# A change to a kernel

A Trainium2 kernel in raw Bass. Each change is traced through the code before it is run; then its result is given, and at the end why.

## The inputs

From the reference program:

~~~python
kernel_name = 'mk_sandwich_d1_jaxref_r8_2fe901'
~~~

The reference program's inputs, by name, type and shape:

~~~text
L0_attn_x: float32 [1, 2048, 128]
L0_attn_Wq: float32 [128, 128]
L0_attn_Wk: float32 [128, 128]
L0_attn_Wv: float32 [128, 128]
L0_attn_gq: float32 [8]
L0_attn_gk: float32 [8]
L0_attn_Wo: float32 [128, 128]
L0_attn_bo: float32 [128]
L0_attn_ln_w: float32 [128]
L0_attn_ln_b: float32 [128]
L0_ffn_ln_gamma: float32 [128]
L0_ffn_ln_beta: float32 [128]
L0_ffn_router_w: float32 [128, 8]
L0_ffn_gate_up_w: float32 [8, 128, 1024]
L0_ffn_down_w: float32 [8, 512, 128]
L0_ffn_shared_gate_up_w: float32 [128, 256]
L0_ffn_shared_down_w: float32 [128, 128]
~~~

## The kernel

This version passes the check below. Parts that the changes do not touch are left out, as marked.

~~~python
from contextlib import ExitStack
import concourse.bass as bass
from concourse import mybir
P = 128
T = 2048
D = 128
H = 16
HD = D // H
SLOTS = 4
G = 4
NG = H // G
TB = 512
SUB = TB // P
NB = T // TB
ST = T // P
E = 8
F = 512
FC = F // P
NQKV = 3 * D + H
NT = 15
NU = NT + 1
WE = 2 * F + FC * D
GS, DS = 3, 5
ROUNDS = NG * ST
LAG = 3
THRESH, SHARP, EPS, NORM_EPS = 0.29514, 15.0, 1e-5, 1e-12
QK_SCALE = 64.0
RSQRT_MAGIC = 1597463007.0
# ... lines 29 to 34 left out
ALU = mybir.AluOpType
ACT = mybir.ActivationFunctionType
AX_X = mybir.AxisListType.X
LOW_SLOT, HIGH_AGAIN, LOW_AGAIN = (1, 2), (2, 1), (3, 3)
C_ID, C_MA, C_MB, C_IO = 0, P, 2 * P, 3 * P
C_FULL, C_UPTO, C_TILE = C_IO + E, C_IO + E + SUB, C_IO + E + SUB + E * E
V_LNW, V_LNB, V_GAM, V_BET, V_GQ, V_GK, V_BO = 0, 1, 2, 3, 4, 5, 5 + HD
V_GROW, V_BROW = V_BO + D, V_BO + 2 * D
NCONST, NVEC = C_TILE + NT, 5 + HD + 3 * D
K_IDENT, K_UNDER, K_ONES = 0, P, 2 * P
S_X, S_W, S_D, S_HI, S_LO, S_SIG, S_PROD, S_OUT, S_GAM, S_BET, S_RX = range(11)
X_TOP, HID_BITS = 14, 22
OUT_ROUND, TURN_ROUND, ROUTE_ROUND, RANK_ROUND = 1, 8, 9, 11
FINISH_ROUNDS = (37, 38, 40, 41, 43, 44, 46)
FIRST_PART, LAST_PART = 23, 60
CARRIED = (5, 12, 13, 14, 15, 16, 17, 18, 19, 20)
SPLIT_SHARED_ROUND = 13
SHARED_PARTS = {0: 21, 1: 21, 2: 22}
PROJECT_ROUND = LAST_PART + 1
GATE_ROUNDS = (ST - 1, 2 * ST - 1, 3 * ST - 1, LAST_PART)
MAX_ROUND, BOUND_ROUND, SCALE_ROUND, SPLIT_ROUND = 17, 26, 29, 33
PROLOGUE = [("tokens", 0), ("project", 0), ("square", 0), ("tokens", 1), ("project", 1), ("high", 0),
            ("square", 1), ("turn", 0), ("tokens", 2), ("rounds", 1), ("high", 1), ("project", 2),
            ("square", 2), ("turn", 1), ("tokens", 3), ("rounds", 1), ("high", 2), ("project", 3), ("rounds", 1),
            ("square", 3), ("turn", 2), ("rounds", 2), ("high", 3), ("rounds", 3), ("turn", 3)]
WIDE_FROM = 9
def score_pair(n):
    return (n - 2 * WIDE_FROM) % 3 if n >= 2 * WIDE_FROM else n % 2
def scores_before(n):
    return max([m + 1 for m in range(max(n - 40, 0), n) if score_pair(m) == score_pair(n)], default=0)
PARTS = [(u, part) for u in range(1, NU) for part in (0, 1, 2)] + [(u, 1) for u in range(NU, NU + LAG)]
CARRIED_PARTS = PARTS[LAST_PART + 1 - FIRST_PART:]
def parts_in(i, k):
    parts = [(i - 1, *CARRIED_PARTS[n])
             for n, at in enumerate(CARRIED) if at == k and i > 1]
    parts += [(i, 0, part) for part, at in SHARED_PARTS.items() if at == k]
    if FIRST_PART <= k <= LAST_PART:
        parts.append((i, *PARTS[k - FIRST_PART]))
    return parts if i > 0 else []
def build(nc, x, wqkv, vecs, consts, ident16, wo, router, gu, down, out):
    ctx = ExitStack()
    with ctx:
        def sb(name, shape, dt=F32):
            return ctx.enter_context(nc.sbuf_tensor(name, shape, dt))
        def sem(name):
            return ctx.enter_context(nc.semaphore(name))
# ... lines 81 to 152 left out
        def gu_in(e):
            return work[:, e * WE:e * WE + (2 * F if e < E else 2 * P)]
        def down_in(e):
            return work[:, e * WE + 2 * F:(e + 1) * WE] if e < E else work[:, e * WE + 2 * P:e * WE + 3 * P]
# ... lines 157 to 162 left out
        NQK = 2 * SUB * H
        with ExitStack() as pro_ctx:
            def scratch(name, shape, dt=F32):
                return pro_ctx.enter_context(nc.sbuf_tensor(name, shape, dt))
# ... lines 167 to 184 left out
        q_dram = nc.dram_tensor("q_dram", (NB, P, NG, TB), F16).ap()
        gu_dram = nc.dram_tensor("gu_dram", (E, P, 4 * F), F16).ap()
        dn_dram = nc.dram_tensor("dn_dram", (E, P, 2 * FC * D), F16).ap()
        bound_dram = nc.dram_tensor("bound_dram", (P * 3,), F32).ap()
        xs_dram = nc.dram_tensor("xs_dram", (NT * P, 2 * D), F16).ap()
        ys_dram = [nc.dram_tensor(f"ys_dram{n}", (NT * P, D), F32).ap() for n in (0, 1)]
        S = ctx.enter_context(nc.psum_tensor("S", [P, G, TB], F32))
        AV = ctx.enter_context(nc.psum_tensor("AV", [P, TB], F32))
        GB = ctx.enter_context(nc.psum_tensor("GB", [P, TB], F32))
        UO = ctx.enter_context(nc.psum_tensor("UO", [P, 2, TB], F32))
        UB, OB = UO[:, 0, :], UO[:, 1, :]
        ident = const_sb[:, C_ID:C_ID + P]
        iota = const_sb[:, C_IO:C_IO + E]
        def col(n):
            return vec_sb[:, n:n + 1]
# ... lines 200 to 243 left out
        vg_ready = sem("vg_ready")
        qk_tr = sem("qk_tr")
        qk_copied = sem("qk_copied")
        q_saved = sem("q_saved")
        act_warm = sem("act_warm")
        q_staged = [sem(f"q_staged{g}") for g in range(NG)]
# ... lines 250 to 275 left out
        def late(i):
            return i == NB
        def gate_bank(i, u):
            return S[:, 0, :] if late(i) and u % 2 else GB[:]
        def up_bank(i, u):
            return (S[:, 1, :] if u % 2 else UB) if late(i) else GB[:]
        def shared_bank(i):
            return UB if late(i) else GB[:]
        def y_bank(i, u):
            return ((OB if u % 2 else AV[:]) if late(i) or (i == NB - 1 and u >= NU - LAG) else GB[:])[:, 0:D]
        def tile_bank(i, t):
            return S[:, 2 + t % 2, :].bitcast(F16)[:, 0:2 * P] if late(i) else GB[:].bitcast(F16)[:, (2 + t % 2) * 2 * P:(3 + t % 2) * 2 * P]
        def high_by_act(i, u):
            return late(i) or i == NB - 1 and u >= NU - 2
        def place_of(i, t, ring, loaded, more, extra, first):
            if late(i) and first <= t < first + len(more):
                return more[t - first], extra[t - first], 16
            m = (i - 1) * NT + (t - len(more) if late(i) and t >= first else t)
            return ring[:, m % len(loaded), :], loaded[m % len(loaded)], (m // len(loaded) + 1) * 16
        def reader_of(i, t, depth, more, first):
            if late(i) and first <= t < first + len(more):
                return 0
            v = (t - len(more) if late(i) and t >= first else t) - depth
            if v < 0:
                i, v = i - 1, v + NT
            elif late(i) and v >= first:
                v += len(more)
            return (i - 1) * NU + v + 2 if i > 0 else 0
        def gu_place(i, t):
            return place_of(i, t, gu_ring, gu_loaded, gu_more, gu_extra, 1)
        def dn_place(i, t):
            return place_of(i, t, dn_ring, dn_loaded, dn_more, dn_extra, 0)
        def turned_with(u):
            return (0, 1) if u == 0 else tuple(range(u + 1, min(u + 2, NT)))
        def turned_until(u):
            return min(u + 2, NT)
        def tile_group(t):
            return 0 if t < 2 else 1 if t < 8 else 2
        def scale(n):
            return scl[:, n:n + 1]
        def score_banks(i, k, half):
            pair = score_pair(2 * (i * ROUNDS + k) + half)
            return UO[:] if pair == 2 else S[:, 2 * pair:2 * pair + 2, :]
        def turned_bank(b, n):
            dst = (q_out if b else qT[:]) if n < 2 else kT[:, :, b * TB:(b + 1) * TB]
            return dst[:, 2 * (n % 2):2 * (n % 2) + 2, :], (UB, OB)[n % 2].bitcast(F16).rearrange("p (g t) -> p g t", g=2)
# ... lines 322 to 334 left out
            def __init__(self, eng, s, base):
                self.eng, self.s, self.base, self.n = eng, s, base, 0
            def count(self, ins):
                self.n += 1
                ins.then_inc(self.s, 1)
            def after(self, n):
                self.eng.wait_ge(self.s, self.base + n)
            def __call__(self, ins, alone=False):
                self.count(ins)
                self.eng.wait_ge(self.s, self.base + self.n)
                if alone:
                    self.eng.memset(pause[:], 0.0)
        def wait(eng, s, value):
            if not isinstance(value, int) or value > 0:
                eng.wait_ge(s, value)
        block = ctx.enter_context(nc.Block())
        @block.sync
        def _(sp):
# ... lines 353 to 363 left out
            for b in range(NB):
                sp.wait_ge(qk_copied, 4 * b + 2)
                sp.dma_start(q_dram[b], q_out if b else qT[:]).then_inc(q_saved, 16)
            def stage(i, g):
                sp.wait_ge(gateb_mm, i * NG + g + 1)
                sp.wait_ge(score_mm, 2 * (i * ROUNDS + (g + 1) * ST))
                sp.dma_start(qT[:, g, :], q_dram[i + 1, :, g, :]).then_inc(q_staged[g], 16)
            def residual(i):
                wait(sp, out_ready, i - 2)
                sp.dma_start(x1[i % 2], x[:, (i - 1) * SUB:i * SUB, :]).then_inc(in_x1, 16)
            def save_weights(e):
                sp.wait_ge(weights_split, e + 1)
                sp.dma_start(gu_dram[e], gu_ring[:, e % GS, :]).then_inc(weights_saved[e % GS], 16)
                sp.dma_start(dn_dram[e], dn_ring[:, e % GS, :]).then_inc(weights_saved[e % GS], 16)
            def load_weights(i, t):
                e = sp.value_load(tile_e[0:1, i % 2, t:t + 1], min_val=0, max_val=E - 1)
                if late(i) and t == 0:
                    sp.wait_ge(av_mm, NB * ROUNDS)
                wait(sp, up_mm, reader_of(i, t, GS, gu_more, 1))
                to, loaded, _ = gu_place(i, t)
                sp.dma_start(to, gu_dram[bass.ds(e, 1)].rearrange("o p n -> p (o n)")).then_inc(loaded, 16)
                wait(sp, down_mm, reader_of(i, t, DS, dn_more, 0))
                to, loaded, _ = dn_place(i, t)
                sp.dma_start(to, dn_dram[bass.ds(e, 1)].rearrange("o p n -> p (o n)")).then_inc(loaded, 16)
            def load_tiles(i, n):
                t0, t1 = ((0, 2), (2, 8), (8, NT))[n]
                if n == 0:
                    sp.wait_ge(scattered, i * 2 * SUB * 16)
                    wait(sp, tile_mm, (i - 1) * NT)
                sp.dma_start(xg[:, t0:t1, :], xs_dram[t0 * P:t1 * P, :].rearrange("(n p) d -> p n d", p=P)).then_inc(tiles_in[n], 16)
            def save_y(i, t):
                if t == 0:
                    wait(sp, y_gathered[i % 2], (i - 1) // 2 * 2 * SUB * 16)
                sp.wait_ge(y_ready, (i - 1) * NU + t + 2)
                sp.dma_start(ys_dram[i % 2][t * P:(t + 1) * P, :], y_out[:, t, :]).then_inc(y_saved, 16)
            def save_result(i):
                sp.wait_ge(out_ready, i)
                sp.dma_start(out[:, (i - 1) * SUB:i * SUB, :], result).then_inc(out_saved, 16)
            def experts(i, attention):
# ... lines 403 to 429 left out
                for t in range(3, NT):
                    while attention and (staged + 1) * ST < FIRST_PART + 3 * (t - 3) + 2:
                        stage(i, staged)
                        staged += 1
                    load_weights(i, t)
                    if t >= 6:
                        save_y(i, t - 6)
                    if t == 11 and 1 < i < NB:
                        save_result(i - 1)
                save_y(i, NT - 6)
                for g in range(staged, NG if attention else 0):
                    stage(i, g)
            sp.wait_ge(q_saved, 16 * NB)
            stage(0, 0)
            sp.wait_ge(bound_ready, 1)
            sp.dma_start(bound_dram.rearrange("(p n) -> p n", n=3), bound[:]).then_inc(bound_saved, 16)
            sp.wait_ge(bound_saved, 16)
            sp.dma_start(bounds[:], bound_dram.partition_broadcast(P)).then_inc(in_bounds, 16)
            stage(0, 1)
            for e in range(E):
                save_weights(e)
            stage(0, 2)
            sp.wait_ge(weights_split, E + 1)
            residual(1)
            stage(0, 3)
            for n in range(GS):
                sp.wait_ge(weights_saved[n], len(range(n, E, GS)) * 32)
            for i in range(1, NB + 1):
                experts(i, i < NB - 1)
                if i < NB:
                    residual(i + 1)
            save_result(NB - 1)
            save_result(NB)
            sp.wait_ge(out_saved, 16 * (NB + 1))
            for g in range(NG):
                sp.wait_ge(q_staged[g], (NB - 1) * 16)
        @block.gpsimd
        def _(pool):
            nc.gpsimd.memset(gu_ring[:].rearrange("p n d -> p (n d)")[:, 0:NT * 2 * D], 0.0).then_inc(cleared, 1)
            for b in range(NB):
                for done, src, dst in ((hi_ready, (0, 0), HIGH_AGAIN), (lo_ready, LOW_SLOT, LOW_AGAIN)):
                    for w in (0, 1):
                        pool.wait_ge(done, b * 2 + w + 1)
                        nc.gpsimd.tensor_scalar(split[:, w, :, dst[w], :], split[:, w, :, src[w], :], 1.0, 0.0,
                                                ALU.mult, ALU.add).then_inc(repeated, 1)
            def scatter(i, pairs):
                if pairs[0] == 0:
                    pool.wait_ge(slot_ready, i)
                    pool.wait_ge(row_ready, i * 2)
                    if i == 1:
                        pool.wait_ge(xs_cleared, 16)
                    for n in range(3):
                        wait(pool, tiles_in[n], (i - 1) * 16)
                for n in pairs:
                    nc.gpsimd.indirect_dma_start(
                        xs_dram, bass.IndirectOffsetOnAxis(ap=slot[:, i % 2, n:n + 1], axis=0),
                        xrow[:, n % SUB, :], None).then_inc(scattered, 16)
            def gather(i, pairs):
                if pairs[0] == 0:
                    pool.wait_ge(y_saved, i * NT * 16)
                    if i == 1:
                        pool.wait_ge(q_saved, NB * 16)
                    if not late(i):
                        wait(pool, out_ready, i - 1)
                for n in pairs:
                    nc.gpsimd.indirect_dma_start(
                        (y_last if late(i) else y_tok)[:, n // SUB, n % SUB, :], None, ys_dram[i % 2],
                        bass.IndirectOffsetOnAxis(ap=slot[:, i % 2, n:n + 1], axis=0)).then_inc(y_gathered[i % 2], 16)
            def product(i, u):
                n = (i - 1) * NU + u
                pool.wait_ge(prod_ready, n + 1)
                pool.wait_ge(sg_ready, n + 1)
                if n >= 2:
                    pool.wait_ge(hid_split, n - 1)
                nc.gpsimd.tensor_tensor(hid[u % 2], prod[u % 2], sg[u % 2], ALU.mult).then_inc(hid_ready, 1)
            for i in range(1, NB + 1):
                if i == 1:
                    scatter(i, range(8))
                elif late(i):
                    scatter(i, range(8))
                    product(i - 1, NU - 2)
                    product(i - 1, NU - 1)
                else:
                    scatter(i, (0, 1, 2, 3))
                    product(i - 1, NU - 2)
                    scatter(i, (4, 5, 6, 7))
                    product(i - 1, NU - 1)
                for u in range(NU if late(i) else NU - 2):
                    product(i, u)
                    if late(i) and 1 <= u <= 2 * SUB:
                        gather(i - 1, (u - 1,))
                    elif 1 < i < NB and 1 <= u <= SUB:
                        gather(i - 1, (2 * u - 2, 2 * u - 1))
            gather(NB, range(8))
        @block.scalar
        def _(act):
            for dst, src in ((const_sb, consts), (vec_sb, vecs), (id16, ident16)):
                act.dma_start(dst[:], src).then_inc(in_const, 16)
            act.wait_ge(setup, 1)
            nc.scalar.activation(twt[:, 0, 0, 0:1], sig_bias[:], ACT.Sigmoid).then_inc(act_warm, 1)
            def transposed(b):
                act.wait_ge(hT_mm, b + 1)
                wait(act, qkv_mm, b * SUB)
                nc.scalar.activation(hT, UB, ACT.Copy).then_inc(hT_ready, 1)
            def project(b):
                if b >= 2:
                    act.wait_ge(lo_ready, 2 * b - 2)
                for j in range(SUB):
                    act.wait_ge(qkv_mm, b * SUB + j + 1)
                    nc.scalar.activation(raw[b % 2][:, j, :], (GB, OB)[j % 2][:, 0:NQKV], ACT.Copy).then_inc(raw_ready, 1)
            def square(b):
                act.wait_ge(raw_ready, b * SUB + SUB)
                nc.scalar.activation(sq.rearrange("p (s n) d -> p s n d", s=SUB), heads[b % 2], ACT.Square).then_inc(sq_ready, 1)
            def high_parts(b):
                act.wait_ge(unit_ready, b + 1)
                for w in (0, 1):
                    nc.scalar.activation(split[:, w, :, 0, :].rearrange("p (s h) d -> p s h d", s=SUB),
                                         heads[b % 2][:, :, w * H:(w + 1) * H, :], ACT.Copy).then_inc(hi_ready, 1)
            def turn(b):
                for n in range(4):
                    if n == 0 and b >= 2:
                        act.wait_ge(q_saved, b * 16)
                    act.wait_ge(qk_tr, b * 4 + n + 1)
                    nc.scalar.activation(*turned_bank(b, n), ACT.Copy).then_inc(qk_copied, 1)
            def silu(i, c):
                n = (i - 1) * NU + c
                act.wait_ge(gate_clipped, n + 1)
                if n >= 2:
                    act.wait_ge(hid_ready, n - 1)
                nc.scalar.activation(sg[c % 2], gate_c[c % 2], ACT.Sigmoid, scale=scale(S_SIG)).then_inc(sg_ready, 1)
            def tile_copied(i, t):
                act.wait_ge(tile_mm, (i - 1) * NT + t + 1)
                act.wait_ge(up_mm, (i - 1) * NU + t - 1 if t >= 3 else (i - 2) * NU + t + NT - 1)
                nc.scalar.activation(xT[:, t % 3, :], tile_bank(i, t), ACT.Copy).then_inc(tile_turned, 1)
            def hidden_high(i, c):
                n = (i - 1) * NU + c
                act.wait_ge(hid_ready, n + 1)
                if n >= LAG:
                    act.wait_ge(down_mm, n - LAG + 1)
                nc.scalar.activation(hid_hi[:, n % LAG], hid[c % 2], ACT.Copy).then_inc(hid_high, 1)
            def top_weights(i):
                act.wait_ge(diff_ready, i)
                nc.scalar.activation(twt[:, i % 2, 0, :], tdiff[:], ACT.Sigmoid, scale=-1.0).then_inc(twt_ready, 1)
                nc.scalar.activation(twt[:, i % 2, 1, :], tdiff[:], ACT.Sigmoid).then_inc(twt_ready, 1)
            def sigmoids(i, k):
                for half in (0, 1):
                    act.wait_ge(score_mm, i * 2 * ROUNDS + 2 * k + half + 1)
                    nc.scalar.activation(
                        res[:, k % 2, 2 * half:2 * half + 2, :].rearrange("p h t -> p (h t)"),
                        score_banks(i, k, half).rearrange("p h t -> p (h t)"), ACT.Sigmoid,
                        bias=-SHARP * THRESH, scale=SHARP / (QK_SCALE * QK_SCALE)).then_inc(sig_done, 1)
            def rounds(i, experts, first=0):
                for k in range(first, ROUNDS):
                    sigmoids(i, k)
                    if experts:
                        if k == ROUTE_ROUND:
                            top_weights(i)
                        for j, u, part in parts_in(i, k):
                            if part == 0:
                                silu(j, u)
            done = 0
            for what, b in PROLOGUE:
                if what == "rounds":
                    for k in range(done, done + b):
                        sigmoids(0, k)
                    done += b
                else:
                    if (what, b) == ("turn", NB - 1):
                        continue
                    {"tokens": transposed, "project": project, "square": square, "high": high_parts, "turn": turn}[what](b)
            rounds(0, False, done)
            for i in range(1, NB):
                rounds(i, True)
            top_weights(NB)
            for u, part in CARRIED_PARTS:
                if part == 0:
                    silu(NB - 1, u)
            for u in range(NU + 1):
                if u < NU:
                    silu(NB, u)
                if u == 0:
                    hidden_high(NB - 1, NU - 2)
                    hidden_high(NB - 1, NU - 1)
                for t in turned_with(u):
                    tile_copied(NB, t)
                if u > 0:
                    hidden_high(NB, u - 1)
        @block.tensor
        def _(pe):
            pe.wait_ge(in_qkv, 16)
            pe.wait_ge(in_const, 3 * 16)
            def turn_hidden(b, turned):
                pe.wait_ge(h_ready, b * SUB + SUB)
                wait(pe, qk_copied, 4 * turned)
                wait(pe, hT_ready, b)
                for j in range(SUB):
                    mm = nc.tensor.transpose(UB[:, j * P:(j + 1) * P], tok[:, j, :], ident)
                mm.then_inc(hT_mm, 1)
            def project_qkv(b, turned):
                pe.wait_ge(hT_ready, b + 1)
                if b == 0:
                    pe.wait_ge(setup, 4)
                wait(pe, qk_copied, 4 * turned)
                for j in range(SUB):
                    wait(pe, raw_ready, max(b * SUB + j - 1, 0))
                    bank, h, n = (GB, OB)[j % 2], hT[:, j * P:(j + 1) * P], 2 * D + H
                    nc.tensor.matmul(bank[:, 0:n], lnb_all[:], w_qkv[:, 0:n], start=True, stop=False)
                    nc.tensor.matmul(bank[:, 0:n], h, w_scaled[:], start=False, stop=True)
                    nc.tensor.matmul(bank[:, n:NQKV], h, w_qkv[:, n:NQKV], start=True, stop=True).then_inc(qkv_mm, 1)
            def turn_qk(b, projected, tokens):
                pe.wait_ge(raw_ready, projected * SUB)
                pe.wait_ge(hT_ready, tokens)
                pe.wait_ge(hi_ready, b * 2 + 2)
                for n in range(4):
                    pe.wait_ge(lo_ready, b * 2 + n // 2 + 1)
                    pe.wait_ge(repeated, b * 4 + n // 2 + 3)
                    if n >= 2:
                        pe.wait_ge(qk_copied, b * 4 + n - 1)
                    bank = (UB, OB)[n % 2][:].bitcast(F16)
                    for gg in (0, 1):
                        for j in range(SUB):
                            first = j * H + (2 * (n % 2) + gg) * G
                            mm = nc.tensor.transpose(
                                bank[:, gg * TB + j * P:gg * TB + (j + 1) * P],
                                split[:, n // 2, first:first + G, :, :].rearrange("p n s d -> p (n s d)"), id16[:, K_IDENT:K_IDENT + P])
                    mm.then_inc(qk_tr, 1)
            def scores(i, k):
                g, s = k // ST, k % ST
                if i == 0:
                    pe.wait_ge(qk_copied, 4 * (s // SUB + 1))
                elif s == 0:
                    pe.wait_ge(q_staged[g], i * 16)
                for j in range(G):
                    if j % 2 == 0:
                        wait(pe, sig_done, scores_before(2 * (i * ROUNDS + k) + j // 2))
                        if (i, k, j) == (0, WIDE_FROM, 0):
                            pe.wait_ge(qk_copied, 4 * NB)
                        banks = score_banks(i, k, j // 2)
                    r = slice(32 * j, 32 * j + 32)
                    mm = nc.tensor.matmul(banks[:, j % 2, :], kT[r, g, s * P:(s + 1) * P], qT[r, g, :], start=True, stop=True)
                    if j % 2 == 1:
                        mm.then_inc(score_mm, 1)
            def values(i, k):
                g, s = k // ST, k % ST
                if s == 0:
                    wait(pe, coll_ready, i * NG + g)
                if i == 0:
                    pe.wait_ge(vg_ready, s // SUB + 1)
                for j in range(G):
                    if j % 2 == 0:
                        pe.wait_ge(sig_done, i * 2 * ROUNDS + 2 * k + j // 2 + 1)
                    mm = nc.tensor.matmul(AV[32 * j:32 * j + HD, :], vg[:, s, G * g + j, :], res[:, k % 2, j, :],
                                          start=s == 0, stop=s == ST - 1)
                mm.then_inc(av_mm, 1)
            def gate_rows(i, g, readers):
                free(readers)
                if i == 0 and g == 0:
                    pe.wait_ge(setup, 7)
                nc.tensor.matmul(GB[:], gm_a[:], qT[:, g, :], start=True, stop=False)
                nc.tensor.matmul(GB[:], gm_b[:], qT[:, g, :], start=False, stop=True).then_inc(gateb_mm, 1)
            def project_first(i, g, readers):
                if g == 0:
                    free(readers)
                    if i == 0:
                        pe.wait_ge(in_w, 2 * 16)
                pe.wait_ge(coll_ready, i * NG + g + 1)
                for j in range(SUB):
                    nc.tensor.matmul(GB[:, j * D:(j + 1) * D], coll[:, g, j * P:(j + 1) * P], wo_sb[:, g, :],
                                     start=g == 0 and j == 0, stop=False)
            def project_last(i):
                pe.wait_ge(coll_ready, i * NG)
                for j in range(SUB):
                    mm = nc.tensor.matmul(GB[:, j * D:(j + 1) * D], coll[:, NG - 1, j * P:(j + 1) * P], wo_sb[:, NG - 1, :],
                                          start=False, stop=j == SUB - 1)
                mm.then_inc(proj_mm, 1)
            def turn_tokens(i):
                pe.wait_ge(n2_ready, i)
                for j in range(SUB):
                    mm = nc.tensor.transpose(GB[:, j * P:(j + 1) * P], tok[:, j, :], ident)
                mm.then_inc(n2_mm, 1)
            def route(i):
                pe.wait_ge(xn_ready, i * 3 - 2)
                for j in range(SUB):
                    mm = nc.tensor.matmul(GB[:, j * E:(j + 1) * E], xnT[:, j * P:(j + 1) * P], rws[:], start=True, stop=True)
                mm.then_inc(router_mm, 1)
            def free(readers):
                for s, value in readers:
                    wait(pe, s, value)
            def rank(i, readers):
                free(readers)
                pe.wait_ge(mask_ready, i)
                under, ones = id16[:, K_UNDER:K_UNDER + P], id16[:, K_ONES:K_ONES + P]
                for j in range(SUB):
                    for m in range(j + 1):
                        nc.tensor.matmul(GB[:, j * E:(j + 1) * E], under if m == j else ones, mask[:, m, :], start=m == 0, stop=m == j)
                for m in range(SUB):
                    mm = nc.tensor.matmul(GB[:, SUB * E:(SUB + 1) * E], ones, mask[:, m, :], start=m == 0, stop=m == SUB - 1)
                mm.then_inc(rank_mm, 1)
            def turn_tile(i, t):
                pe.wait_ge(tiles_in[tile_group(t)], i * 16)
                if t >= 2 and late(i):
                    pe.wait_ge(tile_turned, (i - 1) * NT + t - 1)
                for w in (0, 1):
                    mm = nc.tensor.transpose(tile_bank(i, t)[:, w * P:(w + 1) * P], xg[:, t, w * P:(w + 1) * P], id16[:, K_IDENT:K_IDENT + P])
                mm.then_inc(tile_mm, 1)
            def three_passes(bank, w_hi, w_lo, v_hi, v_lo, first=True, last=True):
                for n, (w, v) in enumerate(((w_hi, v_hi), (w_hi, v_lo), (w_lo, v_hi))):
                    mm = nc.tensor.matmul(bank, w, v, start=first and n == 0, stop=last and n == 2)
                return mm
            def expand(bank, u, i, w):
                if u == 0:
                    g = gu_shared[:].rearrange("p (h w n) -> p h w n", h=2, w=2)
                    return three_passes(bank, g[:, 0, w, :], g[:, 1, w, :], xn_hi[:], xn_lo[:])
                g = gu_place(i, u - 1)[0].rearrange("p (h w n) -> p h w n", h=2, w=2)
                v = xT[:, (u - 1) % 3, :]
                for c in range(FC):
                    f = slice(c * P, (c + 1) * P)
                    mm = three_passes(bank[:, f], g[:, 0, w, f], g[:, 1, w, f], v[:, 0:P], v[:, P:2 * P])
                return mm
# ... lines 749 to 759 left out
            def up(i, u, readers):
                n, m = (i - 1) * NU + u, (i - 1) * NT + u - 1
                free(readers)
                expand(up_bank(i, u), u, i, 1).then_inc(up_mm, 1)
                return [(prod_ready, n + 1)]
# ... lines 765 to 786 left out
            def turn_tiles(i, u, readers):
                free(readers)
                for t in turned_with(u):
                    turn_tile(i, t)
                return [(tile_turned, (i - 1) * NT + turned_until(u))]
# ... lines 792 to 802 left out
            def rounds(i, experts, first=0):
                readers = [(gateb_copied, i * NG)] if experts else [(qk_copied, 4 * NB)]
                for k in range(first, ROUNDS):
                    parts = parts_in(i, k)
                    scores(i, k)
                    if experts:
                        if k == OUT_ROUND:
                            project_last(i)
                            readers = [(proj_read, i)]
                        if k == TURN_ROUND:
                            free(readers)
                            turn_tokens(i)
                        if k == ROUTE_ROUND:
                            route(i)
                            readers = [(diff_ready, i)]
                        if k == RANK_ROUND:
                            rank(i, readers)
                            readers = [(place_ready, i)]
                    for j, u, part in parts[:1]:
                        readers = unit_part(j, u, part, readers)
                    if PROJECT_ROUND <= k < PROJECT_ROUND + NG - 1:
                        project_first(i, k - PROJECT_ROUND, readers)
                    if k > 0:
                        values(i, k - 1)
                    elif i > 0:
                        values(i - 1, ROUNDS - 1)
                    if (i, LAG, 1) in parts:
                        readers = shared_out(i, readers)
                    for j, u, part in parts[1:]:
                        readers = unit_part(j, u, part, readers)
                    if k in GATE_ROUNDS:
                        g = GATE_ROUNDS.index(k)
                        gate_rows(i, g, readers)
                        readers = [(gateb_copied, i * NG + g + 1)]
            def late_out(i, u):
                n = (i - 1) * NU + u
                if u == 0:
                    shared_out(i, [(prod_ready, n + LAG)])
                else:
                    hidden_out(i, u, [(y_ready, n - 1)])
            done, tokens, projected, turned = 0, 0, 0, 0
            for what, b in PROLOGUE:
                if what == "tokens":
                    turn_hidden(b, turned)
                    tokens += 1
                elif what == "project":
                    project_qkv(b, turned)
                    projected += 1
                elif what == "turn":
                    turn_qk(b, projected, tokens)
                    turned += 1
                elif what == "rounds":
                    for k in range(done, done + b):
                        scores(0, k)
# ... lines 857 to 871 left out
                readers = unit_part(NB - 1, u, part, readers)
            for u in range(NU):
                n = (NB - 1) * NU + u
                gate(NB, u, readers if u == 0 else [(gate_clipped, n - 1)] if u >= 2 else [])
                if u == 0:
                    up(NB, u, [])
                if u < LAG:
                    late_out(NB - 1, NU - LAG + u)
                else:
                    late_out(NB, u - LAG)
                turn_tiles(NB, u, [])
                if u > 0:
                    up(NB, u, [(prod_ready, n - 1)] + ([(y_ready, (NB - 1) * NU + 1)] if u == LAG + 1 else []))
            for u in range(NU - LAG, NU):
                late_out(NB, u)
        @block.vector
        def _(dve):
            v = nc.vector
            v.memset(sig_bias[:], -SHARP * THRESH).then_inc(setup, 1)
            v.memset(AV[:], 0.0).then_inc(setup, 1)
            v.memset(pause[:], 0.0).then_inc(out_saved, 16)
            s_var, s_t, s_fac = (small[:, n, :] for n in range(3))
            def stats(link, src, first=0, count=SUB):
                for j in range(count):
                    ins = v.bn_stats(bst[:, j, :], src(j))
                    if j < count - 1:
                        link.count(ins)
                    else:
                        link(ins, alone=True)
                aggregate(link, first, count)
            def aggregate(link, first=0, count=SUB):
                for j in range(count):
                    ins = v.bn_aggr(mv[:, first + j, :], bst[:, j, :])
                    if j < count - 1:
                        link.count(ins)
                    else:
                        link(ins)
            def variance(link, out, j0, j1, second):
                e = (1.0 + EPS, EPS * EPS) if second else (1.0, EPS)
                link(v.tensor_scalar(out, mv[:, j0:j1, 1], *e, ALU.mult, ALU.add))
            link = Steps(dve, pro, 0)
            def norms(j0, j1):
                stats(link, lambda j: x_sb[:, j0 + j, :], j0, j1 - j0)
                for n in (0, 1):
                    variance(link, var12[:, n, j0:j1], j0, j1, n)
                rsqrt(link, var12[:, :, j0:j1], fac12[:, :, j0:j1], fac_t[:, :, j0:j1])
                if j0 == 0:
                    dve.wait_ge(in_const, 3 * 16)
                    v.tensor_copy(lnb_all[:], col(V_LNB).to_broadcast([P, P])).then_inc(setup, 1)
                link(v.tensor_tensor(fac2[:, j0:j1], fac12[:, 1, j0:j1], var12[:, 1, j0:j1], ALU.mult))
                link(v.tensor_tensor(fac2[:, j0:j1], fac2[:, j0:j1], fac12[:, 0, j0:j1], ALU.mult))
            def tokens(b):
                wait(dve, hT_mm, b)
                for j in range(b * SUB, (b + 1) * SUB):
                    v.tensor_scalar(tok[:, j % SUB, :], x_sb[:, j, :], mv[:, j, 0:1], fac12[:, 1, j:j + 1],
                                    ALU.subtract, ALU.mult).then_inc(h_ready, 1)
            def set_up():
                dve.wait_ge(in_qkv, 16)
                gk = vec_sb[:, V_GK:V_GK + HD].unsqueeze(1).to_broadcast([P, H, HD])
                link(v.tensor_tensor(gk_prod[:], w_qkv[:, D:2 * D].rearrange("p (h d) -> p h d", d=HD), gk, ALU.mult))
                link(v.tensor_reduce(w_qkv[:, 2 * D:2 * D + H], gk_prod[:], AX_X, ALU.add))
                v.tensor_scalar(w_scaled[:], w_qkv[:, 0:2 * D + H], col(V_LNW), None, ALU.mult).then_inc(setup, 1)
            def gate_weights():
                v.tensor_copy(gq16[:, 0:1], col(V_GQ)).then_inc(setup, 1)
                dve.wait_ge(setup, 5)
                link(v.tensor_tensor(gq_parts[:, 0:1], col(V_GQ), gq16[:, 0:1], ALU.subtract))
                link(v.tensor_copy(gq16[:, 1:2], gq_parts[:, 0:1]))
                link(v.tensor_tensor(gq_parts[:, 1:2], gq_parts[:, 0:1], gq16[:, 1:2], ALU.subtract))
                link(v.tensor_copy(gq16[:, 2:3], gq_parts[:, 1:2]))
                link(v.tensor_copy(gq_parts[:, 2:5], gq16[:, 0:3]))
                link(v.tensor_scalar(gm_t[:], const_sb[:, C_MA:C_MA + P], gq_parts[:, 2:3], None, ALU.mult))
                v.scalar_tensor_tensor(out=gm_a[:], in0=const_sb[:, C_MB:C_MB + P], scalar=gq_parts[:, 3:4], in1=gm_t[:],
                                       op0=ALU.mult, op1=ALU.add).then_inc(setup, 1)
                v.tensor_scalar(gm_b[:], const_sb[:, C_MA:C_MA + P], gq_parts[:, 4:5], None, ALU.mult).then_inc(setup, 1)
            def unit(b):
                if 0 < b < NB - 1:
                    tokens(b + 1)
                dve.wait_ge(sq_ready, b + 1)
                link(v.tensor_reduce(ssq[:], sq, AX_X, ALU.add))
                link(v.tensor_scalar(ssq[:], ssq[:], NORM_EPS * NORM_EPS, None, ALU.max))
                rsqrt(link, ssq[:], rn[:], rn_t[:])
                rn_heads = rn[:].rearrange("p (s n) -> p s n", s=SUB)
                gk_heads = gk_s[:].rearrange("p (s h) -> p s h", s=SUB)
                link(v.tensor_scalar(rn_t[:], rn[:], QK_SCALE, None, ALU.mult))
                v.tensor_tensor(heads[b % 2], heads[b % 2], rn_t[:].rearrange("p (s n) -> p s n", s=SUB).unsqueeze(3)
                                .to_broadcast([P, SUB, 2 * H, HD]), ALU.mult).then_inc(unit_ready, 1)
                link(v.tensor_tensor(gk_heads, raw[b % 2][:, :, 2 * D:2 * D + H], rn_heads[:, :, H:2 * H], ALU.mult))
                link(v.tensor_tensor(gk_heads, gk_heads, fac2[:, b * SUB:(b + 1) * SUB].unsqueeze(2).to_broadcast([P, SUB, H]), ALU.mult))
            def gated_values(b):
                v.tensor_tensor(vg[:, b * SUB:(b + 1) * SUB, :, :],
                                raw[b % 2][:, :, 2 * D + H:NQKV].rearrange("p s (h d) -> p s h d", d=HD),
                                gk_s[:].rearrange("p (s h) -> p s h", s=SUB).unsqueeze(3).to_broadcast([P, SUB, H, HD]),
                                ALU.mult).then_inc(vg_ready, 1)
            def low_parts(b):
                for w in (0, 1):
                    dve.wait_ge(hi_ready, b * 2 + w + 1)
                    hi, lo = (split[:, w, :, n, :].rearrange("p (s h) d -> p s h d", s=SUB) for n in (0, LOW_SLOT[w]))
                    v.tensor_tensor(lo, heads[b % 2][:, :, w * H:(w + 1) * H, :], hi, ALU.subtract).then_inc(lo_ready, 1)
            dve.wait_ge(in_x, 16)
            norms(0, SUB)
            tokens(0)
            set_up()
            dve.wait_ge(in_xs, 16)
            norms(SUB, ST)
            tokens(1)
            for b in range(NB):
                unit(b)
                gated_values(b)
                low_parts(b)
            gate_weights()
            dve.wait_ge(q_saved, (NB - 1) * 16)
            for n in range(4):
                dve.wait_ge(qk_tr, (NB - 1) * 4 + n + 1)
                v.tensor_copy(*turned_bank(NB - 1, n)).then_inc(qk_copied, 1)
            def collapse(i, g):
                dve.wait_ge(av_mm, i * ROUNDS + (g + 1) * ST)
                dve.wait_ge(gateb_copied, i * NG + g + 1)
                if g == 0:
                    wait(dve, proj_mm, i)
                v.tensor_tensor(coll[:, g, :], AV[:], gate_q[:], ALU.mult).then_inc(coll_ready, 1)
            def attention_out(i, link):
                dve.wait_ge(proj_mm, i)
                sums = []
                for j in range(SUB + 1):
                    if j < SUB:
                        link.count(v.tensor_tensor(tok[:, j, :], GB[:, j * D:(j + 1) * D], vec_sb[:, V_BO:V_BO + D], ALU.add))
                        sums.append(link.n)
                    if j > 0:
                        link.after(sums[j - 1])
                        link.count(v.bn_stats(bst[:, j - 1, :], tok[:, j - 1, :]))
                link.after(link.n)
                dve.memset(pause[:], 0.0).then_inc(proj_read, 1)
                aggregate(link)
                variance(link, s_var, 0, SUB, False)
                rsqrt(link, s_var, s_fac, s_t)
                for j in range(SUB):
                    ins = v.tensor_scalar(tok[:, j, :], tok[:, j, :], mv[:, j, 0:1], s_fac[:, j:j + 1], ALU.subtract, ALU.mult)
                    if j < SUB - 1:
                        link.count(ins)
                    else:
                        link(ins)
                dve.wait_ge(in_x1, i * 16)
                link(v.tensor_tensor(x1[i % 2], tok[:], x1[i % 2], ALU.add))
                stats(link, lambda j: x1[i % 2][:, j, :])
                if i > 1:
                    unit_part(i - 1, *CARRIED_PARTS[0])
                variance(link, s_var, 0, SUB, True)
                rsqrt(link, s_var, s_fac, s_t)
                for j in range(SUB):
                    ins = v.tensor_scalar(tok[:, j, :], x1[i % 2][:, j, :], mv[:, j, 0:1], s_fac[:, j:j + 1], ALU.subtract, ALU.mult)
                    if j < SUB - 1:
                        link.count(ins)
                    else:
                        ins.then_inc(n2_ready, 1)
            def expert_in(i):
                dve.wait_ge(n2_mm, i)
                v.tensor_scalar(xnT, GB[:], scale(S_GAM), scale(S_BET), ALU.mult, ALU.add).then_inc(xn_ready, 1)
            def shared_in(i):
                dve.wait_ge(xn_ready, i * 3 - 2)
                v.tensor_copy(xn_hi[:], xnT).then_inc(xn_ready, 1)
                dve.wait_ge(xn_ready, i * 3 - 1)
                v.tensor_tensor(xn_lo[:], xnT, xn_hi[:], ALU.subtract).then_inc(xn_ready, 1)
            def rows_scaled(i, link):
                rows = [grow[:, n, :].unsqueeze(1).to_broadcast([P, SUB, D]) for n in (0, 1)]
                link(v.tensor_tensor(xa, tok[:], rows[0], ALU.mult))
                link(v.tensor_tensor(xa, xa, rows[1], ALU.add))
            def rows_split(i):
                wait(dve, scattered, (i - 1) * 2 * SUB * 16)
                v.tensor_copy(xrow[:, :, 0:D], xa).then_inc(row_ready, 1)
                dve.wait_ge(row_ready, i * 2 - 1)
                v.tensor_tensor(xrow[:, :, D:2 * D], xa, xrow[:, :, 0:D], ALU.subtract).then_inc(row_ready, 1)
            def choose(i, link):
                dve.wait_ge(router_mm, i)
                link(v.tensor_copy(logit[:], GB[:, 0:SUB * E].rearrange("p (s e) -> p s e", s=SUB)), alone=True)
                for j in range(SUB):
                    ins = v.max(top[:, j, :], logit[:, j, :])
                    if j < SUB - 1:
                        link.count(ins)
                    else:
                        link(ins)
                v.tensor_tensor(tdiff[:], top[:, :, 1], top[:, :, 0], ALU.subtract).then_inc(diff_ready, 1)
                for j in range(SUB):
                    ins = v.max_index(topi[:, j, :], top[:, j, :], logit[:, j, :])
                    if j < SUB - 1:
                        link.count(ins)
                    else:
                        link(ins)
                link(v.tensor_copy(topf[:], topi[:, :, 0:2]))
                for n in (0, 1):
                    link(v.tensor_tensor(hot[:, n], iota.unsqueeze(1).to_broadcast([P, SUB, E]),
                                         topf[:, :, n:n + 1].to_broadcast([P, SUB, E]), ALU.is_equal))
                v.tensor_tensor(mask[:], hot[:, 0], hot[:, 1], ALU.add).then_inc(mask_ready, 1)
            def places(i, link):
                dve.wait_ge(rank_mm, i)
                k4 = const_sb[:, C_FULL:C_FULL + SUB]
                under = const_sb[:, C_UPTO:C_UPTO + E * E].rearrange("p (a b) -> p a b", a=E)
                link(v.tensor_tensor(full[:], GB[:, SUB * E:(SUB + 1) * E].unsqueeze(2).to_broadcast([P, E, SUB]),
                                     k4.unsqueeze(1).to_broadcast([P, E, SUB]), ALU.is_gt))
                link(v.tensor_reduce(tiles[:], full[:], AX_X, ALU.add))
                link(v.tensor_tensor(upto[:], tiles[:].unsqueeze(1).to_broadcast([P, E, E]), under, ALU.mult))
                link(v.tensor_reduce(ends[:], upto[:], AX_X, ALU.add))
                link(v.tensor_tensor(starts[:], ends[:], tiles[:], ALU.subtract))
                v.scalar_tensor_tensor(out=place[:], in0=starts[:].unsqueeze(1).to_broadcast([P, SUB, E]), scalar=float(P),
                                       in1=GB[:, 0:SUB * E].rearrange("p (s e) -> p s e", s=SUB), op0=ALU.mult, op1=ALU.add).then_inc(place_ready, 1)
                dve.wait_ge(place_ready, i)
                link(v.tensor_tensor(picked[:], hot[:], place[:].unsqueeze(1).to_broadcast([P, 2, SUB, E]), ALU.mult))
                link(v.tensor_reduce(slotf[:], picked[:].rearrange("p n s e -> p (n s) e"), AX_X, ALU.add))
                v.tensor_copy(slot[:, i % 2, :], slotf[:]).then_inc(slot_ready, 1)
                link(v.tensor_tensor(over[:], const_sb[:, C_TILE:C_TILE + NT].unsqueeze(2).to_broadcast([P, NT, E]),
                                     ends[:].unsqueeze(1).to_broadcast([P, NT, E]), ALU.is_ge))
                link(v.tensor_reduce(tilef[:], over[:], AX_X, ALU.add))
                v.tensor_scalar(tile_e[:, i % 2, :], tilef[:], float(E - 1), None, ALU.min).then_inc(tile_ready, 1)
            def hidden(i, u, part):
                n = (i - 1) * NU + u
                if part == 0:
                    dve.wait_ge(gate_mm, n + 1)
                    if n >= 2:
                        dve.wait_ge(sg_ready, n - 1)
                    v.tensor_scalar(gate_c[u % 2], gate_bank(i, u), scale(S_HI), scale(S_LO), ALU.min, ALU.max).then_inc(gate_clipped, 1)
# ... lines 1091 to 1097 left out
            def hidden_low(i, u):
                n = (i - 1) * NU + u
                if not high_by_act(i, u):
                    dve.wait_ge(hid_ready, n + 1)
                    if n >= LAG:
                        dve.wait_ge(down_mm, n - LAG + 1)
                    v.tensor_copy(hid_hi[:, n % LAG], hid[u % 2]).then_inc(hid_high, 1)
                dve.wait_ge(hid_high, n + 1)
                v.tensor_tensor(hid_lo[:, n % LAG], hid[u % 2], hid_hi[:, n % LAG], ALU.subtract).then_inc(hid_split, 1)
            def tile_copied(i, t):
                dve.wait_ge(tile_mm, (i - 1) * NT + max(t + 1, 2))
                if t >= 3 or i > 1:
                    dve.wait_ge(up_mm, (i - 1) * NU + t - 1 if t >= 3 else (i - 2) * NU + t + NT - 1)
                v.tensor_copy(xT[:, t % 3, :], tile_bank(i, t)).then_inc(tile_turned, 1)
            def outputs(i, u):
                dve.wait_ge(down_mm, (i - 1) * NU + u + 1)
                if u == 0:
                    v.tensor_scalar(acc[i % 2], shared_bank(i).rearrange("p (s d) -> p s d", s=SUB), scale(S_OUT), None, ALU.mult).then_inc(y_ready, 1)
                    return
                if u == 1:
                    wait(dve, y_saved, (i - 1) * NT * 16)
                v.tensor_scalar(y_out[:, u - 1, :], y_bank(i, u), scale(S_OUT), None, ALU.mult).then_inc(y_ready, 1)
            def drain(i, n):
                if n < 2:
                    hidden_low(i, NU - 2 + n)
                outputs(i, NU - LAG + n)
            def unit_part(i, u, part):
                if part == 0:
                    hidden(i, u, 0)
                elif part == 1:
                    if not late(i):
                        for t in turned_with(u):
                            tile_copied(i, t)
                        if u > LAG:
                            outputs(i, u - LAG)
                    if late(i) and u < LAG:
                        outputs(i - 1, NU - LAG + u)
                    elif late(i):
                        outputs(i, u - LAG)
                    if late(i) and u < 2:
                        hidden_low(i - 1, NU - 2 + u)
                    elif 2 <= u < NU + 2:
                        hidden_low(i, u - 2)
                    if u == LAG and not late(i):
                        outputs(i, u - LAG)
                else:
                    hidden(i, u, 2)
            def weight_max(e):
                if e % 3 == 0:
                    dve.wait_ge(in_weights[e // 3], 3 * 32)
                for n, src in enumerate((gu_in(e), down_in(e))):
                    link.count(v.tensor_reduce(wmax[:, n, e:e + 1], src, AX_X, ALU.max, apply_absolute_value=True))
            def bound_all():
                link.after(link.n)
                link.count(v.tensor_reduce(bound[:, 1:3], wmax[:], AX_X, ALU.max))
                link(v.tensor_reduce(bound[:, 0:1], vec_sb[:, V_GAM:V_BET + 1], AX_X, ALU.add, apply_absolute_value=True))
                v.tensor_scalar(bound[:, 0:1], bound[:, 0:1], 11.32, None, ALU.mult).then_inc(bound_ready, 1)
# ... lines 1155 to 1161 left out
                def col_of(n):
                    return scl[:, n:n + 1]
# ... lines 1164 to 1223 left out
            def gates(i, g):
                dve.wait_ge(gateb_mm, i * NG + g + 1)
                wait(dve, coll_ready, i * NG + g)
                v.tensor_scalar(gate_q[:], GB[:], 1.0 / QK_SCALE, None, ALU.mult).then_inc(gateb_copied, 1)
            def rounds(i, experts):
                for k in range(ROUNDS):
                    if experts:
                        if k == OUT_ROUND:
                            attention_out(i, link)
                        if k == TURN_ROUND:
                            expert_in(i)
                        if k == ROUTE_ROUND:
                            choose(i, link)
                            rows_scaled(i, link)
                        if k == RANK_ROUND:
                            rows_split(i)
                            places(i, link)
                        for j, u, part in parts_in(i, k):
                            if k != CARRIED[0]:
                                unit_part(j, u, part)
                        if k == SPLIT_SHARED_ROUND:
                            shared_in(i)
                    else:
                        if MAX_ROUND <= k < MAX_ROUND + E + 1:
                            weight_max(k - MAX_ROUND)
                        if k == BOUND_ROUND:
                            bound_all()
                        if k == SCALE_ROUND:
                            scale_all()
                        if k >= SPLIT_ROUND and (k - SPLIT_ROUND) % 2 == 0 and k < SPLIT_ROUND + 2 * (E + 1):
                            split_weights((k - SPLIT_ROUND) // 2)
                    if k % ST == 0 and k > 0:
                        collapse(i, k // ST - 1)
                    elif k == 0 and i > 0:
                        collapse(i - 1, NG - 1)
                    if k in GATE_ROUNDS:
                        gates(i, GATE_ROUNDS.index(k))
                    if i > 1 and k in FINISH_ROUNDS:
                        finish(i - 1, link, FINISH_ROUNDS.index(k))
            rounds(0, False)
# ... lines 1264 to 1272 left out
            for u, part in CARRIED_PARTS[1:-LAG]:
                unit_part(NB - 1, u, part)
                if u == NU - 2 and part == 0:
                    shared_in(NB)
            for u in range(NU):
# ... lines 1278 to 1284 left out
def _layout(inputs):
# ... lines 1286 to 1296 left out
    gq = np.tile(a["attn_gq"], P // HD)[:, None]
# ... lines 1298 to 1313 left out
def kernel(**inputs):
# ... lines 1315 to 1320 left out
    for name, a in _layout(inputs).items():
        a = _np.ascontiguousarray(a)
        arrays[f"in_{name}"] = a
        args.append(nc.dram_tensor(f"in_{name}", a.shape, _mybir.dt.from_np(a.dtype), kind="ExternalInput").ap())
    args.append(nc.dram_tensor("out_0", (P, ST, D), _mybir.dt.float32, kind="ExternalOutput").ap())
# ... lines 1326 to 1330 left out
~~~

## The check

Each version is built for the chip and then run in the instruction-level simulator with its race detector on. The run must end, and the outputs must be finite and agree with the reference within bounds. A version can fail by a data race, a semaphore race, a deadlock, NaN or inf, wrong values, a read of memory that it has not written, or a refusal by the build. The simulator fills memory that was never written with NaN and refuses most reads of bytes that still belong to an earlier tile.

## Change 1, to the kernel above

~~~diff
--- before.py
+++ after.py
@@ -547,8 +547,6 @@
                                          heads[b % 2][:, :, w * H:(w + 1) * H, :], ACT.Copy).then_inc(hi_ready, 1)
             def turn(b):
                 for n in range(4):
-                    if n == 0 and b >= 2:
-                        act.wait_ge(q_saved, b * 16)
                     act.wait_ge(qk_tr, b * 4 + n + 1)
                     nc.scalar.activation(*turned_bank(b, n), ACT.Copy).then_inc(qk_copied, 1)
             def silu(i, c):
@@ -594,7 +592,7 @@
                         sigmoids(0, k)
                     done += b
                 else:
-                    if (what, b) == ("turn", NB - 1):
+                    if what == "turn" and b > 0:
                         continue
                     {"tokens": transposed, "project": project, "square": square, "high": high_parts, "turn": turn}[what](b)
             rounds(0, False, done)
@@ -974,15 +972,20 @@
             dve.wait_ge(in_xs, 16)
             norms(SUB, ST)
             tokens(1)
+            def turn(b):
+                if b >= 2:
+                    dve.wait_ge(q_saved, b * 16)
+                for n in range(4):
+                    dve.wait_ge(qk_tr, b * 4 + n + 1)
+                    v.tensor_copy(*turned_bank(b, n)).then_inc(qk_copied, 1)
             for b in range(NB):
                 unit(b)
                 gated_values(b)
                 low_parts(b)
+                if b >= 2:
+                    turn(b - 1)
             gate_weights()
-            dve.wait_ge(q_saved, (NB - 1) * 16)
-            for n in range(4):
-                dve.wait_ge(qk_tr, (NB - 1) * 4 + n + 1)
-                v.tensor_copy(*turned_bank(NB - 1, n)).then_inc(qk_copied, 1)
+            turn(NB - 1)
             def collapse(i, g):
                 dve.wait_ge(av_mm, i * ROUNDS + (g + 1) * ST)
                 dve.wait_ge(gateb_copied, i * NG + g + 1)
~~~

### Trace

1. The diff, hunk by hunk.
   - Hunk 1: ACT `turn(b)` loses `act.wait_ge(q_saved, b * 16)` for b >= 2. It touches the q_out staging and semaphore `q_saved`.
   - Hunk 2: the ACT prologue now skips every "turn" with b > 0, where it used to skip only b = 3. It touches `qk_copied` increments 5 to 12, banks UB and OB, and destinations q_out and kT.
   - Hunk 3: DVE gets `turn(b)`, with a `q_saved` wait for b >= 2 and four `qk_tr` waits, each followed by a `tensor_copy` that increments `qk_copied`. It is called as turn(b - 1) after `low_parts(b)` for b = 2, 3, and as turn(3) after `gate_weights()`. So turn(1) follows low_parts(2), turn(2) follows low_parts(3), and turn(3) keeps its place.

2. Removed wait. ACT now runs only turn(0). The dropped condition `n == 0 and b >= 2` was false for b = 0, so no live wait is lost on ACT. For b = 2 and b = 3, DVE waits `q_saved` >= 32 and >= 48, the values the old code used. This hunk closes.

3. Count of `qk_copied`. ACT gives 4 for b = 0. DVE gives 4 each for b = 1, 2, 3. The total is 16 = 4 * NB, as scores at (0, WIDE_FROM, 0) expects. SP waits `4 * b + 2`, which is 2, 6, 10, 14; these values are still produced in principle. What remains is when each is produced.

4. Operands of the new copies. `turned_bank(b, n)` returns a destination [P, 2, TB] in q_out or kT and a source that is UB or OB bitcast to F16. That is one PSUM input read by VectorE into SBUF, and the Trainium skill's PSUM page lets VectorE read any dtype at an element-aligned address. The passing code already issued exactly this copy for b = 3. No illegal operand appears.

5. PE order through the prologue, with `turned` at each entry: tokens 0 (0), project 0 (0), tokens 1 (0), project 1 (0), turn 0, after which turned = 1; tokens 2 (1), scores 0, project 2 (1), turn 1, after which turned = 2; tokens 3 (2), and so on. Can PE get to turn 1?
   - turn_hidden(2, 1) waits `qk_copied` >= 4, which ACT turn(0) supplies.
   - scores(0, 0) waits `qk_copied` >= 4.
   - project_qkv(2, 1) waits `hT_ready` >= 3, supplied by ACT transposed(2), and `qk_copied` >= 4.
   - All are met, so PE enters turn_qk(1, 3, 3).

6. turn_qk(1, 3, 3) on PE. It waits `raw_ready` >= 12 (ACT project(2)), `hT_ready` >= 3, and `hi_ready` >= 4 (ACT high 1). For n = 0 and 1 it waits `lo_ready` >= 3 and `repeated` >= 7; low_parts(1) and Pool's b = 1 pass meet these. The `qk_tr` count reaches 6. For n = 2 the code is `if n >= 2: pe.wait_ge(qk_copied, b * 4 + n - 1)`, so `qk_copied` >= 5. Before the change ACT turn(1) supplied the fifth increment. Now the only printed source is DVE turn(1).

7. DVE on its way to turn(1). For b = 0 it runs unit, gated_values and low_parts(0). For b = 1 it runs unit(1), which includes tokens(2), then low_parts(1). The new condition `b >= 2` is false both times. For b = 2:
   - unit(2) calls tokens(3), which waits `hT_mm` >= 3. PE tokens 2 gives that.
   - `sq_ready` >= 3 comes from ACT square 2.
   - `unit_ready` becomes 3, and gated_values(2) runs.
   - low_parts(2) has `dve.wait_ge(hi_ready, b * 2 + w + 1)`, so >= 5 at w = 0.
   - turn(1) comes only after that.

8. Who makes `hi_ready` 5? ACT `high_parts(2)`, at ("high", 2) in PROLOGUE. ACT order from the middle: tokens 2, rounds 1 (sigmoids(0, 0)), high 1, project 2, square 2, turn 1 (now skipped), tokens 3, rounds 1, high 2. So high_parts(2) stands behind transposed(3) and sigmoids(0, 1).

9. Can transposed(3) finish before DVE turn(1)? It begins with `act.wait_ge(hT_mm, b + 1)`, so >= 4. The fourth `hT_mm` increment is in PE turn_hidden(3, 2), which follows turn_qk(1) in PE's stream. PE is held at n = 2 of turn_qk(1) on `qk_copied` >= 5. Even past that point, turn_hidden(3, 2) has `wait(pe, qk_copied, 4 * turned)`, so >= 8, which also needs all of turn(1).

10. The cycle, written out:
    - PE, turn_qk(1) n = 2: needs `qk_copied` 5 from DVE turn(1).
    - DVE, low_parts(2), ahead of turn(1): needs `hi_ready` 5 from ACT high_parts(2).
    - ACT, transposed(3), ahead of high_parts(2): needs `hT_mm` 4 from PE turn_hidden(3), behind turn_qk(1).

    Could another engine break it? Pool increments `repeated`, and SP increments `q_saved` after `qk_copied` >= 4 * b + 2; in the printed lines neither increments `qk_copied`, `hi_ready` or `hT_mm`. An engine's own instruction stream does not pass a wait it has not met. The ring does not depend on timing.

11. Check that step 10 does not misread the passing code. There ACT ran turn(1) between square 2 and tokens 3. It needed `qk_tr` 5 to 8, available from PE with `qk_copied` fed back by ACT itself, and no DVE work of b = 2 stood in the way. After it PE reached tokens 3, ACT ran transposed(3), then high 2. The old b = 3 turn on DVE was harmless because high 3 precedes turn 3 and no later prologue entry needs it. For b = 1 that slack is absent.

12. Remaining places. Turn(2) is placed after low_parts(3), which needs `hi_ready` 7, from ACT high 3. In PE, turn 2 is followed by rounds 2, with no further tokens or project. ACT must pass sigmoids(0, 3) and (0, 4) before high 3. Those need scores that PE issues after turn_qk(2), which waits at n = 2 for `qk_copied` 9 from DVE turn(2), behind low_parts(3). That is a second ring of the same kind, but it is never reached.

13. Could a race be reported before the stop? The DVE copies of turn(1) never run. What runs up to then is turn(0) on ACT, with its `qk_tr` waits unchanged, and the earlier b = 0 to 2 work unchanged. The mixed-engine increments of `qk_copied` begin only with DVE turn(1). The lines of `rsqrt`, `split_weights` and the other left-out parts are not needed for the ring.

14. Weighing. The accounting, operands and `q_saved` order hold, while the three-engine ring in step 10 occurs on every schedule, in block 2 of the prologue and before any new copy executes. The forecast is a hang: PE on `qk_copied` >= 5, DVE on `hi_ready` >= 5, ACT on `hT_mm` >= 4.

Verdict before the run: it deadlocks (chance of passing: 2 in 100).

### Result

The version deadlocked.

~~~text
DeadlockException: Deadlock detected!
simulate(): machine quiescent with 41 timeline(s) still parked — deadlock:
  core 0 I-10353: parked on SemWait { wait: SyncWait { sync_type: semaphore, id: 162, ant_name: Some("hi_ready"), wait_mode: sem_ge_imm, wait_value: Some(5), wait_reg: None }, receive_overhead_ns: 7 }
  core 0 I-1581: parked on SemWait { wait: SyncWait { sync_type: semaphore, id: 162, ant_name: Some("hi_ready"), wait_mode: sem_ge_imm, wait_value: Some(5), wait_reg: None }, receive_overhead_ns: 35 }
[cut]
~~~

## Trying a fix

Step 10 found it: both printed waits, I-10353 and I-1581, are on `hi_ready` >= 5, which `high_parts(2)` must supply behind the stalled PE. Step 12's second ring has the same slip. Each `turn(b - 1)` must precede `low_parts(b)`; one swap cures both.

~~~diff
--- before.py
+++ after.py
@@ -982,7 +982,7 @@
                 unit(b)
                 gated_values(b)
-                low_parts(b)
                 if b >= 2:
                     turn(b - 1)
+                low_parts(b)
             gate_weights()
             turn(NB - 1)
~~~

Turn(1) now needs only block 1's parts, and turn(2) only block 2's; `unit(3)` needs `square(3)`, which PE feeds before turn 2. `high_parts(2)` stays behind `hT_mm` 4 and `high_parts(3)` behind later scores, so `split` is not overwritten early. PE's turn 3 is ordered after DVE's turn(2) only through `lo_ready` 7. That order and left-out aliases are the remaining risk, a small one. Chance of passing: 88 in 100.

The patched version passed the check.

The pass confirms that the patched order ends with right values; it was not run on a chip. It cures the fault and keeps all three turns on DVE, but `low_parts(b)` now stands behind `turn(b - 1)` for b = 2 and 3. The forecast's "needs only block 1's parts" is too narrow: `turn(1)` also stands behind `unit(2)`, and `turn_qk(1)` waits `raw_ready` 12. A turn after `low_parts` of its own block, before the next `unit`, looks free of the ring too (untested).

## Why change 1 failed

The deciding rule is that each engine runs its own stream in order and cannot pass an unmet wait; the order of each stream is read from the code. Before the change, ACT ran `turn(1)` ahead of `transposed(3)` and `turn(2)` ahead of `high_parts(3)`. A chip would hang too (not run), since the Trainium skill's page on debugging hangs names unsatisfiable semaphore waits as a cause.

The trace in hindsight. The forecast was right. Step 10 decided it, building on steps 6 to 9, which hold. The message confirms DVE's value in the ring; the values for PE and ACT rest on the code. Step 12's second ring recounts too, and the patched version breaks it because `turn(2)` precedes `low_parts(3)`, though no run shows that ring by itself. The trace left out that Pool's repeat loop for b = 2 stops on the same count as DVE, which likely accounts for one of the two printed waits.

To carry over. When work that some other engine waits for moves into a different engine's stream, list every wait ahead of that work in its new stream and follow each back, through the in-order streams, to see whether its producer stands behind the instruction that waits for the work.
